# A change to a kernel

A Trainium2 kernel in raw Bass. Each change is traced through the code before it is run; then its result is given, and at the end why.

## The inputs

The reference program's inputs, by name, type and shape:

~~~text
L0_attn_inputs: float32 [32, 256, 128]
L0_attn_Wq: float32 [128, 64]
L0_attn_Wk: float32 [128, 64]
L0_attn_Wg1: float32 [128, 16]
L0_attn_Wg2: float32 [16, 64]
L0_attn_Wv: float32 [128, 128]
L0_attn_Wg: float32 [128, 128]
L0_attn_bg: float32 [128]
L0_attn_Wo: float32 [128, 128]
L0_ffn_router_w: float32 [8, 128]
L0_ffn_w1: float32 [8, 128, 256]
L0_ffn_w2: float32 [8, 256, 128]
~~~

## The kernel

This version passes the check below. Parts that the changes do not touch are left out, as marked.

~~~python
from contextlib import ExitStack
import concourse.bass as bass
from concourse import mybir
ALU = mybir.AluOpType
ACT = mybir.ActivationFunctionType
AX_X = mybir.AxisListType.X
F32 = mybir.dt.float32
F16 = mybir.dt.float16
U32 = mybir.dt.uint32
P = 128
TILES = 4
TOK = TILES * P
HEADS, DK, DV = 16, 4, 8
KW = HEADS * DK
SW = HEADS * DK * DV
EXPERTS = 8
FH = 2
GATE_NORM = 16.0
EPS = 1e-5
CQ, CK, CG, CR, CV, CO, CW = 0, 64, 128, 192, 200, 328, 456
def gla_moe_kernel(nc, x, Wq, Wk, Wg1, Wg2, Wv, Wg, bg, Wo, router_w, w1, w2, out):
    blocks = x.shape[0] * x.shape[1] // TOK
    assert blocks % 2 == 0 and blocks >= 6
    xb = x.rearrange("(n s) (c p) d -> n p (s c) d", s=2, p=P)
    ob = out.rearrange("(n s) (c p) d -> n p (s c) d", s=2, p=P)
    with ExitStack() as ctx:
        def sb(name, shape, dt=F32):
            return ctx.enter_context(nc.sbuf_tensor(name, shape, dt))
        def sem(name):
            return ctx.enter_context(nc.semaphore(name))
        def ps(name):
            return ctx.enter_context(nc.psum_tensor(name, [P, 512], F32))
        h_ps = [ps(f"h_ps{i}") for i in range(2)]
        y_ps = [ps(f"y_ps{i}") for i in range(2)]
        proj_ps = ps("proj_ps")
        state_ps = [ps(f"state_ps{i}") for i in range(2)]
        turn_ps = ps("turn_ps")
# ... lines 38 to 45 left out
        vmean = sb("vmean", [P, HEADS])
        bg_row, ones_row, bias = sb("bg_row", [1, P]), sb("ones_row", [1, P]), sb("bias", [P, P])
        ident, tri, first_half = sb("ident", [P, P]), sb("tri", [P, P]), sb("first_half", [P, P])
        second_half, last_row, decay_sum = sb("second_half", [P, P]), sb("last_row", [P, P]), sb("decay_sum", [P, P])
        expert_no = sb("expert_no", [P, TILES, EXPERTS])
        minus_half = sb("minus_half", [P, TILES * HEADS])
        x_in = [sb(f"x_in{i}", [P, TILES, P]) for i in range(2)]
        x_res = [sb(f"x_res{i}", [P, TILES, P]) for i in range(2)]
        y_out = [sb(f"y_out{i}", [P, TILES, P]) for i in range(2)]
        acc = [sb(f"acc{i}", [P, TILES, P]) for i in range(2)]
        attn = [sb(f"attn{i}", [P, TOK]) for i in range(2)]
# ... lines 57 to 65 stand in the diff
        xn = sb("xn", [P, TILES, P])
        kg_neg, kg_exp, kg_ln, log_g = (sb(n, [P, TILES, KW]) for n in ("kg_neg", "kg_exp", "kg_ln", "log_g"))
        e_pos, e_neg = sb("e_pos", [P, TILES, KW]), sb("e_neg", [P, TILES, KW])
        top, top_no = sb("top", [P, TILES, 8]), sb("top_no", [P, TILES, 8], U32)
        top_nof, gap, gap_t = sb("top_nof", [P, TILES, 8]), sb("gap", [P, TILES]), sb("gap_t", [P, TILES])
        p1, p2 = sb("p1", [P, TILES]), sb("p2", [P, TILES])
        pick1, pick2 = sb("pick1", [P, TILES, EXPERTS]), sb("pick2", [P, TILES, EXPERTS])
        kv = [sb(f"kv{i}", [P, SW]) for i in range(4)]
        carry = [sb(f"carry{i}", [P, SW]) for i in range(2)]
# ... lines 75 to 81 stand in the diff
        sil_t, fin1, fin2 = (sb(n, [P, TOK]) for n in ("sil_t", "fin1", "fin2"))
        h_act = [sb(f"h_act{i}", [P, TOK]) for i in range(2)]
        h_hi = [sb(f"h_hi{i}", [P, TOK], F16) for i in range(4)]
# ... lines 85 to 91 stand in the diff
        ln_step, rstd_done, xn_done = sem("ln_step"), sem("rstd_done"), sem("xn_done")
        xt_turned, xt_hi_done, xt_lo_done = sem("xt_turned"), sem("xt_hi_done"), sem("xt_lo_done")
        proj_done, proj_copied = sem("proj_done"), sem("proj_copied")
# ... lines 95 to 126 stand in the diff
            sp.dma_start(x_in[0][:, :, :], xb[0]).then_inc(x_loaded[0], 16)
            for dst, src in ((wall[:, CQ:CQ + KW], Wq), (wall[:, CK:CK + KW], Wk), (wall[:, CV:CV + P], Wv),
                             (wall[:, CO:CO + P], Wg), (wg1_in[:, :], Wg1), (wg2_in[:, :], Wg2),
                             (router_in[:, :], router_w), (wo[:, :], Wo),
                             (bg_row[:, :], bg.rearrange("(a n) -> a n", a=1))):
# ... lines 132 to 159 stand in the diff
            made = 0
            for m, v in ((ident, 0.0), (tri, 1.0), (first_half, 1.0), (second_half, 1.0), (last_row, 1.0),
                         (carry[0], 0.0), (carry[1], 0.0), (minus_half, -0.5)):
                pool.memset(m[:, :], v).then_inc(consts, 1)
                made += 1
            for e in range(EXPERTS):
# ... lines 166 to 168 left out
            for m, op, base, rows, cols, fill in (
                    (ident, ALU.not_equal, 0, 1, -1, 1.0),
                    (tri, ALU.is_ge, 0, -1, 1, 0.0),
                    (first_half, ALU.is_ge, P // 2 - 1, -1, 0, 0.0),
                    (second_half, ALU.is_ge, -(P // 2), 1, 0, 0.0),
# ... lines 174 to 227 stand in the diff
                for f in range(FH):
# ... lines 229 to 300 stand in the diff
            dve.tensor_reduce(vmean[:, :], wall[:, CV:CV + P].rearrange("p (h v) -> p h v", v=DV), AX_X,
                              ALU.add).then_inc(wprep, 1)
            dve.tensor_scalar(wall[:, CK:CK + KW], wall[:, CK:CK + KW], DK ** -0.5, None, ALU.mult).then_inc(wprep, 1)
            dve.wait_ge(wprep_pe, 1)
            dve.tensor_copy(wg1_t[:, :], turn_ps[0:16, 0:P]).then_inc(wprep, 1)
            dve.tensor_copy(wall[:, CR:CR + EXPERTS], turn_ps[:, P:P + EXPERTS]).then_inc(wprep, 1)
            dve.tensor_copy(bias[:, :], turn_ps[:, 2 * P:3 * P]).then_inc(wprep, 1)
            dve.wait_ge(wprep, 5)
            vv = wall[:, CV:CV + P].rearrange("p (h v) -> p h v", v=DV)
            dve.scalar_tensor_tensor(out=vv, in0=vmean[:, :].rearrange("p (h a) -> p h a", a=1).broadcast_to([P, HEADS, DV]),
                                     scalar=-1.0 / DV, in1=vv, op0=ALU.mult, op1=ALU.add).then_inc(wprep, 1)
# ... lines 312 to 327 left out
            def layer_norm(n, half, par):
                wait(dve, x_loaded[par], 16 * (half + 1))
                wait(dve, ln_step, 3 * n - 1)
                wait(dve, xn_done, n)
                wait(dve, rstd_done, n)
                for j in range(TILES):
                    i = dve.bn_stats(stats[:, j, :], x_in[par][:, j, :])
                i.then_inc(ln_step, 1)
                wait(dve, ln_step, 3 * n + 1)
                dve.sem_inc(dve_past, 1)
                for j in range(TILES):
                    i = dve.bn_aggr(moments[:, j, :], stats[:, j, :])
                i.then_inc(ln_step, 1)
                wait(dve, ln_step, 3 * n + 2)
                dve.tensor_scalar(var_eps[:, :], moments[:, :, 1], EPS, None, ALU.add).then_inc(ln_step, 1)
            def normalise(n, half, par):
                wait(dve, rstd_done, n + 1)
                wait(dve, xt_turned, n)
                for j in range(TILES):
                    i = dve.tensor_scalar(xn[:, j, :], x_in[par][:, j, :], moments[:, j, 0:1], rstd[:, j:j + 1],
                                          ALU.subtract, ALU.mult)
                i.then_inc(xn_done, 1)
            def x_low(n, par):
                wait(dve, xt_hi_done, n + 1)
                dve.tensor_tensor(xt_lo[par][:, :], turn_ps[:, :], xt_hi[par][:, :], ALU.subtract).then_inc(xt_lo_done, 1)
            def router(n, par):
# ... lines 354 to 378 left out
                for pick, pk in ((pick1, p1), (pick2, p2)):
                    i = dve.tensor_tensor(pick[:, :, :], pick[:, :, :],
                                          pk[:, :].rearrange("p (t a) -> p t a", a=1).broadcast_to([P, TILES, EXPERTS]), ALU.mult)
                i.then_inc(router_step, 1)
                wait(dve, router_step, 5 * n + 5)
                wait(dve, added, 8 * (n - 1))
                dve.tensor_tensor(mix[par][:, :, :], pick1[:, :, :], pick2[:, :, :], ALU.add).then_inc(mix_done, 1)
            def log_gate(n, par):
                wait(dve, kg_ln_done, n + 1)
                wait(dve, decay_done, n)
                dve.scalar_tensor_tensor(out=log_g[:, :, :], in0=proj[par][:, :, CG:CG + KW], scalar=0.0,
                                         in1=kg_ln[:, :, :], op0=ALU.min, op1=ALU.subtract).then_inc(log_g_done, 1)
            ORDER = (0, 2, 1, 3)
# ... lines 392 to 398 stand in the diff
            def read_state(b, bp, i):
# ... lines 400 to 406 stand in the diff
            def sum_keys(b, bp, i):
                j = ORDER[i]
                wait(dve, qs_done, 4 * b + i + 1)
                if i == 0:
                    wait(dve, o_n_done, b)
                dve.tensor_reduce(o[:, j, :].rearrange("p (h v) -> p h v", h=HEADS),
                                  qs[i % 2][:, :].rearrange("p (h k v) -> p h v k", h=HEADS, k=DK), AX_X,
# ... lines 414 to 420 stand in the diff
                dve.tensor_scalar(o_ve[:, :], o_var[:, :], 4.0 / DV, 4.0 * EPS, ALU.mult,
                                  ALU.add).then_inc(o_ve_done, 1)
            def gate_silu(b):
                wait(dve, gate_t_done, b + 1)
                wait(dve, go_done, b)
                dve.scalar_tensor_tensor(out=gate[:, :, :], in0=gate_t[:, :, :], scalar=1.0, in1=gate_in[:, :, :],
                                         op0=ALU.add, op1=ALU.mult).then_inc(gate_done, 1)
            def gated(b):
                wait(dve, o_r_done, b + 1)
                wait(dve, go_done, b)
                dve.tensor_tensor(o_n[:, :, :].rearrange("p t (h v) -> p (t h) v", v=DV),
                                  o[:, :, :].rearrange("p t (h v) -> p (t h) v", v=DV),
                                  o_r[:, :].rearrange("p (h a) -> p h a", a=1).broadcast_to([P, TILES * HEADS, DV]),
                                  ALU.mult).then_inc(o_n_done, 1)
                wait(dve, o_n_done, b + 1)
                wait(dve, gate_done, b + 1)
                wait(dve, go_turned, b)
                dve.tensor_tensor(go[:, :, :], o_n[:, :, :], gate[:, :, :], ALU.mult).then_inc(go_done, 1)
# ... lines 439 to 445 stand in the diff
            def add_expert(b, bp, e):
                wait(dve, down_done, 8 * b + e + 1)
                if e == 0:
                    wait(dve, mix_done, b + 1)
                    wait(dve, fin1_done, b - 1)
                else:
                    wait(dve, added, 8 * b + e)
# ... lines 453 to 460 left out
            def finish(b, bh, bp):
                wait(dve, attn_done, b + 1)
                wait(dve, out_done, b)
                wait(dve, added, 8 * b + 8)
                dve.tensor_tensor(fin1[:, :], acc[bp][:, :, :].rearrange("p t d -> p (t d)"), attn[bp][:, :],
                                  ALU.mult).then_inc(fin1_done, 1)
                wait(dve, fin1_done, b + 1)
                wait(dve, sil_done, b + 1)
                dve.scalar_tensor_tensor(out=fin2[:, :], in0=sil_t[:, :], scalar=1.0, in1=fin1[:, :], op0=ALU.add,
                                         op1=ALU.mult).then_inc(fin2_done, 1)
                wait(dve, fin2_done, b + 1)
                wait(dve, res_loaded[bp], 16 * (bh + 1))
                wait(dve, stored[bp], 16 * bh)
# ... lines 474 to 528 stand in the diff
            pe.wait_ge(ones_made, 1)
            pe.wait_ge(w_small, 16 * 9)
            pe.transpose(turn_ps[0:16, 0:P], wg1_in[:, :], ident[:, :])
            pe.transpose(turn_ps[:, P:P + EXPERTS], router_in[:, :], ident[0:EXPERTS, 0:EXPERTS])
            pe.matmul(turn_ps[:, 2 * P:3 * P], ones_row[:, :], bg_row[:, :], start=True, stop=True).then_inc(wprep_pe, 1)
            pe.wait_ge(wprep, 5)
            pe.matmul(proj_ps[:, 0:KW], wg1_t[:, :], wg2_in[:, :], start=True, stop=True).then_inc(wprep_pe, 1)
            pe.wait_ge(split_done, 1)
            def three(dst, a_hi, a_lo, b_hi, b_lo, start=True, stop=True):
                pe.matmul(dst, a_hi, b_hi, start=start, stop=False)
                pe.matmul(dst, a_hi, b_lo, start=False, stop=False)
                return pe.matmul(dst, a_lo, b_hi, start=False, stop=stop)
            def up(b, bp, e):
                if e == 0:
                    wait(pe, xt_lo_done, b + 1)
                    if isinstance(b, int) and b == 0:
                        pe.wait_ge(split_done, 3)
                for f in range(FH):
                    h = 2 * e + f
                    wait(pe, gelu_done, 16 * b + h - 1)
                    c = slice(f * P, (f + 1) * P)
                    three(h_ps[f][:, :], w1_hi[:, e, c], w1_lo[:, e, c], xt_hi[bp][:, :],
                          xt_lo[bp][:, :]).then_inc(up_done, 1)
            def down(b, e):
                wait(pe, lo_done, 16 * b + 2 * e + 2)
                wait(pe, added, 8 * b + e - 1)
                for j in range(TILES):
                    c = slice(j * P, (j + 1) * P)
                    for f in range(FH):
                        h = (2 * e + f) % 4
                        i = three(y_ps[e % 2][:, c], h_hi[h][:, c], h_lo[h][:, c], w2_hi[:, e, f, :],
                                  w2_lo[:, e, f, :], start=(f == 0), stop=(f == FH - 1))
                i.then_inc(down_done, 1)
            def project(n, par, j):
                if j == 0:
                    wait(pe, xt_lo_done, n + 1)
                    wait(pe, e_done, 3 * n)
                else:
                    wait(pe, proj_copied, 4 * n + j)
                c = slice(j * P, (j + 1) * P)
                three(proj_ps[:, 0:CW], xt_hi[par][:, c], xt_lo[par][:, c], wall_hi[:, :],
                      wall_lo[:, :]).then_inc(proj_done, 1)
            def states(b, i, j):
                wait(pe, kv_done, 4 * b + i + 1)
                s = j // 2
                if i < 2:
                    wait(pe, qs_done, 4 * (b - 1) + i + 3)
                    pe.matmul(state_ps[s][:, :], tri[:, :], kv[j][:, :], start=True, stop=True).then_inc(state_done, 1)
                else:
                    wait(pe, qs_done, 4 * b + i - 1)
                    wait(pe, carry_done, 2 * b + s + 1)
# ... lines 580 to 633 stand in the diff
def kernel(**inputs):
    import numpy as _np
    import concourse.bacc as _bacc
# ... lines 637 to 651 left out
~~~

## The check

Each version is built for the chip and then run in the instruction-level simulator with its race detector on. The run must end, and the outputs must be finite and agree with the reference within bounds. A version can fail by a data race, a semaphore race, a deadlock, NaN or inf, wrong values, a read of memory that it has not written, or a refusal by the build. The simulator fills memory that was never written with NaN and refuses most reads of bytes that still belong to an earlier tile.

## Change 1, to the kernel above

~~~diff
--- before.py
+++ after.py
@@ -57,9 +57,7 @@
         xt_hi = [sb(f"xt_hi{i}", [P, TOK], F16) for i in range(2)]
         xt_lo = [sb(f"xt_lo{i}", [P, TOK], F16) for i in range(2)]
         proj = [sb(f"proj{i}", [P, TILES, CW]) for i in range(2)]
-        q_dec = [sb(f"q_dec{i}", [P, TILES, KW]) for i in range(2)]
-        k_dec = [sb(f"k_dec{i}", [P, TILES, KW]) for i in range(2)]
-        carry_dec = [sb(f"carry_dec{i}", [P, 2, KW]) for i in range(2)]
+        q_dec, k_dec, carry_dec = sb("q_dec", [P, TILES, KW]), sb("k_dec", [P, TILES, KW]), sb("carry_dec", [P, 2, KW])
         mix = [sb(f"mix{i}", [P, TILES, EXPERTS]) for i in range(2)]
         stats, moments = sb("stats", [P, TILES, 6]), sb("moments", [P, TILES, 2])
         var_eps, rstd = sb("var_eps", [P, TILES]), sb("rstd", [P, TILES])
@@ -75,7 +73,7 @@
         qs = [sb(f"qs{i}", [P, SW]) for i in range(2)]
         o, o_sq = sb("o", [P, TILES, P]), sb("o_sq", [P, TILES, P])
         o_var, o_r = sb("o_var", [P, TILES * HEADS]), sb("o_r", [P, TILES * HEADS])
-        o_ve = sb("o_ve", [P, TILES * HEADS])
+        o_ve, o_ln = sb("o_ve", [P, TILES * HEADS]), sb("o_ln", [P, TILES * HEADS])
         gate_in, gate_t, gate = (sb(n, [P, TILES, P]) for n in ("gate_in", "gate_t", "gate"))
         o_n, go = sb("o_n", [P, TILES, P]), sb("go", [P, TILES, P])
         go_t = sb("go_t", [P, TOK])
@@ -85,7 +83,7 @@
         h_lo = [sb(f"h_lo{i}", [P, TOK], F16) for i in range(4)]
         w_small, w_moe, consts, ones_made = sem("w_small"), sem("w_moe"), sem("consts"), sem("ones_made")
         wprep, wprep_pe, split_done = sem("wprep"), sem("wprep_pe"), sem("split_done")
-        dve_past, pool_past = sem("dve_past"), sem("pool_past")
+        dve_past = sem("dve_past")
         x_loaded = [sem(f"x_loaded{i}") for i in range(2)]
         res_loaded = [sem(f"res_loaded{i}") for i in range(2)]
         stored = [sem(f"stored{i}") for i in range(2)]
@@ -95,32 +93,32 @@
         router_step, gap_done, gap_t_done, mix_done = sem("router_step"), sem("gap_done"), sem("gap_t_done"), sem("mix_done")
         kg_neg_done, kg_exp_done, kg_ln_done, log_g_done = (
             sem("kg_neg_done"), sem("kg_exp_done"), sem("kg_ln_done"), sem("log_g_done"))
-        decay_done, e_done, qk_done = sem("decay_done"), sem("e_done"), sem("qk_done")
+        decay_done, e_done, q_done, k_done = sem("decay_done"), sem("e_done"), sem("q_done"), sem("k_done")
         kv_done, state_done, carry_done = sem("kv_done"), sem("state_done"), sem("carry_done")
-        qs_done, o_done, o_sq_done, o_var_done, o_ve_done, o_r_done = (
-            sem("qs_done"), sem("o_done"), sem("o_sq_done"), sem("o_var_done"), sem("o_ve_done"), sem("o_r_done"))
+        qs_done, o_done, o_sq_done, o_var_done, o_ve_done, o_ln_done, o_r_done = (
+            sem("qs_done"), sem("o_done"), sem("o_sq_done"), sem("o_var_done"), sem("o_ve_done"), sem("o_ln_done"),
+            sem("o_r_done"))
         gate_in_done, gate_t_done, gate_done, o_n_done, go_done = (
             sem("gate_in_done"), sem("gate_t_done"), sem("gate_done"), sem("o_n_done"), sem("go_done"))
         go_turned, go_t_done, wo_done, attn_done = sem("go_turned"), sem("go_t_done"), sem("wo_done"), sem("attn_done")
-        up_done, gelu_done, hi_done, lo_done = sem("up_done"), sem("gelu_done"), sem("hi_done"), sem("lo_done")
+        up_done, gelu_done, lo_done = sem("up_done"), sem("gelu_done"), sem("lo_done")
         down_done, added = sem("down_done"), sem("added")
         sil_done, fin1_done, fin2_done, out_done = sem("sil_done"), sem("fin1_done"), sem("fin2_done"), sem("out_done")
         def wait(eng, s, value):
             if not isinstance(value, int) or value > 0:
                 eng.wait_ge(s, value)
-        def phases(eng, phase, tail):
+        def phases(eng, phase):
             def blk(pair, k):
                 return (2 * pair + k, pair + k // 2, k % 2)
-            phase(None, blk(0, 0), True)
-            phase(blk(0, 0), blk(0, 1), True)
-            phase(blk(0, 1), blk(1, 0), True)
-            phase(blk(1, 0), blk(1, 1), True)
+            phase(None, None, blk(0, 0))
+            phase(None, blk(0, 0), blk(0, 1))
+            phase(blk(0, 0), blk(0, 1), blk(0, 2))
+            phase(blk(0, 1), blk(0, 2), blk(0, 3))
             with eng.Fori(1, blocks // 2 - 1) as pair:
-                phase(blk(pair, 1), blk(pair, 2), True)
-                phase(blk(pair, 2), blk(pair, 3), True)
-            last = blk(0, blocks - 1)
-            phase(last, blk(0, blocks), False)
-            tail(last)
+                phase(blk(pair, 0), blk(pair, 1), blk(pair, 2))
+                phase(blk(pair, 1), blk(pair, 2), blk(pair, 3))
+            phase(blk(0, blocks - 2), blk(0, blocks - 1), None)
+            phase(blk(0, blocks - 1), None, None)
         block = ctx.enter_context(nc.Block())
         @block.sync
         def _(sp):
@@ -132,28 +130,27 @@
                 sp.dma_start(dst, src).then_inc(w_small, 16)
             sp.dma_start(w1_raw[:, :, :], w1.rearrange("e d f -> d e f")).then_inc(w_moe, 16)
             sp.dma_start(w2_raw[:, :, :, :], w2.rearrange("e (h p) d -> p e h d", p=P)).then_inc(w_moe, 16)
-            def phase(cur, nxt, more):
-                n, half, par = nxt
-                if more:
-                    if not (isinstance(n, int) and n == 0):
-                        wait(sp, xn_done, 1 * (n - 1))
-                        sp.dma_start(x_in[par][:, :, :], xb[n]).then_inc(x_loaded[par], 16)
+            def phase(prv, cur, nxt):
+                if nxt is not None and not (isinstance(nxt[0], int) and nxt[0] == 0):
+                    n, half, par = nxt
+                    wait(sp, xn_done, n - 1)
+                    sp.dma_start(x_in[par][:, :, :], xb[n]).then_inc(x_loaded[par], 16)
                 if cur is not None:
                     b, bh, bp = cur
                     wait(sp, out_done, b - 1)
                     sp.dma_start(x_res[bp][:, :, :], xb[b]).then_inc(res_loaded[bp], 16)
-                    store((n - 2, half - 1, par))
+                if prv is not None:
+                    store((prv[0] - 1, prv[1] - 1 + prv[2], 1 - prv[2]))
             def store(blk):
                 b, bh, bp = blk
                 if isinstance(b, int) and b < 0:
                     return
                 wait(sp, out_done, b + 1)
                 sp.dma_start(ob[b], y_out[bp][:, :, :]).then_inc(stored[bp], 16)
-            def tail(blk):
-                store(blk)
-                sp.wait_ge(stored[0], 16 * (blocks // 2))
-                sp.wait_ge(stored[1], 16 * (blocks // 2))
-            phases(sp, phase, tail)
+            phases(sp, phase)
+            store((blocks - 1, blocks // 2 - 1, 1))
+            sp.wait_ge(stored[0], 16 * (blocks // 2))
+            sp.wait_ge(stored[1], 16 * (blocks // 2))
         @block.gpsimd
         def _(pool):
             pool.memset(ones_row[:, :], 1.0).then_inc(ones_made, 1)
@@ -174,54 +171,38 @@
                     (last_row, ALU.is_ge, 1 - P, 1, 0, 0.0)):
                 pool.affine_select(out=m[:, :], in_=m[:, :], compare_op=op, fill=fill, base=base,
                                    pattern=[[cols, P]], channel_multiplier=rows).then_inc(consts, 1)
-            def hi(b, bp, e):
-                for f in range(FH):
-                    h = 2 * e + f
-                    wait(pool, gelu_done, 16 * b + h + 1)
-                    wait(pool, down_done, 8 * b + e - 1)
-                    pool.sem_inc(pool_past, 1)
-                    pool.tensor_copy(h_hi[h % 4][:, :], h_act[f][:, :]).then_inc(hi_done, 1)
             def outer(b, bp, j):
-                wait(pool, qk_done, 2 * b + 2)
-                wait(pool, state_done, 4 * (b - 1) + 4)
-                kk = k_dec[bp][:, j, :].rearrange("p (h k a) -> p h k a", h=HEADS, a=1).broadcast_to([P, HEADS, DK, DV])
+                if j == 0:
+                    wait(pool, k_done, b + 1)
+                    wait(pool, state_done, 4 * b)
+                kk = k_dec[:, j, :].rearrange("p (h k a) -> p h k a", h=HEADS, a=1).broadcast_to([P, HEADS, DK, DV])
                 vv = proj[bp][:, j, CV:CV + P].rearrange("p (h a v) -> p h a v", h=HEADS, a=1).broadcast_to([P, HEADS, DK, DV])
                 pool.tensor_tensor(kv[j][:, :].rearrange("p (h k v) -> p h k v", h=HEADS, k=DK), kk, vv,
                                    ALU.mult).then_inc(kv_done, 1)
-            def phase(cur, nxt, more):
-                n, half, par = nxt
-                for e in range(EXPERTS):
-                    if cur is not None:
-                        b, bh, bp = cur
-                        if e == 0:
-                            outer(b, bp, 0)
-                            outer(b, bp, 2)
-                        if e == 1:
-                            outer(b, bp, 1)
-                            outer(b, bp, 3)
-                            wait(pool, gate_done, b)
-                            pool.tensor_tensor(gate_in[:, :, :], proj[bp][:, :, CO:CO + P],
-                                               bias[:, :].rearrange("p (a n) -> p a n", a=1).broadcast_to([P, TILES, P]),
-                                               ALU.add).then_inc(gate_in_done, 1)
-                        hi(b, bp, e)
-                    if more and e == 0:
-                        wait(pool, ln_step, 3 * n + 3)
-                        wait(pool, xn_done, n)
-                        pool.tensor_tensor(rstd[:, :], var_eps[:, :], minus_half[:, 0:TILES],
-                                           ALU.pow).then_inc(rstd_done, 1)
-                    if more and e == 6:
-                        wait(pool, e_done, 3 * n + 3)
-                        wait(pool, qs_done, 4 * (n - 1))
-                        wait(pool, kv_done, 4 * (n - 1))
-                        pool.tensor_tensor(q_dec[par][:, :, :], proj[par][:, :, CQ:CQ + KW], e_pos[:, :, :],
-                                           ALU.mult).then_inc(qk_done, 1)
-                        pool.tensor_tensor(k_dec[par][:, :, :], proj[par][:, :, CK:CK + KW], e_neg[:, :, :],
-                                           ALU.mult).then_inc(qk_done, 1)
-                    if cur is not None and e == 5:
-                        wait(pool, o_ve_done, b + 1)
-                        wait(pool, o_n_done, b)
-                        pool.tensor_tensor(o_r[:, :], o_ve[:, :], minus_half[:, :], ALU.pow).then_inc(o_r_done, 1)
-            phases(pool, phase, lambda blk: None)
+            def phase(prv, cur, nxt):
+                if nxt is not None:
+                    n, half, par = nxt
+                    wait(pool, ln_step, 3 * n + 3)
+                    wait(pool, xn_done, n)
+                    pool.tensor_tensor(rstd[:, :], var_eps[:, :], minus_half[:, 0:TILES],
+                                       ALU.pow).then_inc(rstd_done, 1)
+                if cur is not None:
+                    b, bh, bp = cur
+                    wait(pool, e_done, 3 * b + 3)
+                    wait(pool, qs_done, 4 * b)
+                    pool.tensor_tensor(k_dec[:, :, :], proj[bp][:, :, CK:CK + KW], e_neg[:, :, :],
+                                       ALU.mult).then_inc(k_done, 1)
+                    outer(b, bp, 0)
+                    outer(b, bp, 2)
+                    pool.tensor_tensor(q_dec[:, :, :], proj[bp][:, :, CQ:CQ + KW], e_pos[:, :, :],
+                                       ALU.mult).then_inc(q_done, 1)
+                    outer(b, bp, 1)
+                    outer(b, bp, 3)
+                    wait(pool, gate_done, b)
+                    pool.tensor_tensor(gate_in[:, :, :], proj[bp][:, :, CO:CO + P],
+                                       bias[:, :].rearrange("p (a n) -> p a n", a=1).broadcast_to([P, TILES, P]),
+                                       ALU.add).then_inc(gate_in_done, 1)
+            phases(pool, phase)
         @block.scalar
         def _(act):
             def gelu(b, e):
@@ -229,72 +210,89 @@
                     h = 2 * e + f
                     wait(act, up_done, 16 * b + h + 1)
                     wait(act, lo_done, 16 * b + h - 1)
+                    wait(act, down_done, 8 * b + e - 1)
+                    act.activation(h_hi[h % 4][:, :], h_ps[f][:, :], ACT.Gelu)
                     act.activation(h_act[f][:, :], h_ps[f][:, :], ACT.Gelu).then_inc(gelu_done, 1)
-            def silu_tanh(b, bp):
-                wait(act, added, 8 * b + 8)
-                wait(act, fin2_done, b)
-                act.activation(sil_t[:, :], acc[bp][:, :, :].rearrange("p t d -> p (t d)"), ACT.Tanh,
-                               scale=0.5).then_inc(sil_done, 1)
-            def phase(cur, nxt, more):
-                n, half, par = nxt
+            def phase(prv, cur, nxt):
                 for e in range(EXPERTS):
                     if cur is not None:
+                        gelu(cur[0], e)
+                    if nxt is not None:
+                        n, half, par = nxt
+                        if e == 1:
+                            wait(act, xt_turned, n + 1)
+                            wait(act, up_done, 16 * (n - 1))
+                            wait(act, proj_done, 4 * (n - 1))
+                            act.activation(xt_hi[par][:, :], turn_ps[:, :], ACT.Copy).then_inc(xt_hi_done, 1)
+                        if e in (2, 3):
+                            for j in (2 * e - 4, 2 * e - 3):
+                                wait(act, proj_done, 4 * n + j + 1)
+                                if j == 0:
+                                    wait(act, gate_in_done, n - 1)
+                                    wait(act, kv_done, 4 * (n - 1))
+                                    wait(act, mix_done, n - 1)
+                                    wait(act, q_done, n - 1)
+                                    wait(act, log_g_done, n - 1)
+                                act.activation(proj[par][:, j, :], proj_ps[:, 0:CW], ACT.Copy).then_inc(proj_copied, 1)
+                        if e == 4:
+                            wait(act, gap_done, n + 1)
+                            wait(act, router_step, 5 * n - 1)
+                            act.activation(gap_t[:, :], gap[:, :], ACT.Tanh, scale=0.5).then_inc(gap_t_done, 1)
+                    if e == 4:
+                        act.preload_act_table_set("natural_log_exp_and_others")
+                    if e == 4 and cur is not None:
                         b, bh, bp = cur
-                        gelu(b, e)
-                        if e == 1 and not (isinstance(b, int) and b == 0):
-                            silu_tanh(b - 1, 1 - bp)
-                        if e == 2:
-                            wait(act, gate_in_done, b + 1)
-                            wait(act, gate_done, b)
-                            act.activation(gate_t[:, :, :], gate_in[:, :, :], ACT.Tanh, scale=0.5).then_inc(gate_t_done, 1)
-                        if e == 4:
-                            wait(act, o_done, 4 * b + 4)
-                            wait(act, o_var_done, b)
-                            act.activation(o_sq[:, :, :], o[:, :, :], ACT.Square).then_inc(o_sq_done, 1)
-                        if e == 6:
-                            wait(act, go_turned, b + 1)
-                            wait(act, wo_done, b)
-                            act.activation(go_t[:, :], turn_ps[:, :], ACT.Copy).then_inc(go_t_done, 1)
-                        if e == 7:
-                            wait(act, wo_done, b + 1)
-                            wait(act, fin1_done, b - 1)
-                            act.activation(attn[bp][:, :], turn_ps[:, :], ACT.Copy).then_inc(attn_done, 1)
-                    if more and e == 1:
-                        wait(act, xt_turned, n + 1)
-                        wait(act, up_done, 16 * (n - 1))
-                        wait(act, proj_done, 4 * (n - 1))
-                        act.activation(xt_hi[par][:, :], turn_ps[:, :], ACT.Copy).then_inc(xt_hi_done, 1)
-                    if more and e in (2, 3):
-                        for j in (2 * e - 4, 2 * e - 3):
-                            wait(act, proj_done, 4 * n + j + 1)
-                            if j == 0:
-                                wait(act, kv_done, 4 * (n - 1))
-                                wait(act, gate_in_done, n - 1)
-                                wait(act, mix_done, n - 1)
-                                wait(act, qk_done, 2 * (n - 1))
-                                wait(act, log_g_done, n - 1)
-                            act.activation(proj[par][:, j, :], proj_ps[:, 0:CW], ACT.Copy).then_inc(proj_copied, 1)
-                    if more and e == 4:
-                        wait(act, gap_done, n + 1)
-                        wait(act, router_step, 5 * n - 1)
-                        act.activation(gap_t[:, :], gap[:, :], ACT.Tanh, scale=0.5).then_inc(gap_t_done, 1)
+                        wait(act, decay_done, b + 1)
+                        wait(act, q_done, b)
+                        wait(act, carry_done, 2 * b)
+                        dec = proj_ps[:, 0:TILES * KW].rearrange("p (t k) -> p t k", t=TILES)
+                        act.activation(e_neg[:, :, :], dec, ACT.Exp, scale=-1.0 / GATE_NORM).then_inc(e_done, 1)
+                        act.activation(e_pos[:, :, :], dec, ACT.Exp, scale=1.0 / GATE_NORM).then_inc(e_done, 1)
+                        act.activation(carry_dec[:, :, :],
+                                       proj_ps[:, TILES * KW:(TILES + 2) * KW].rearrange("p (s k) -> p s k", s=2),
+                                       ACT.Exp, scale=1.0 / GATE_NORM).then_inc(e_done, 1)
+                    if e == 4 and prv is not None:
+                        m = prv[0]
+                        wait(act, o_ve_done, m + 1)
+                        wait(act, o_r_done, m)
+                        act.activation(o_ln[:, :], o_ve[:, :], ACT.Ln).then_inc(o_ln_done, 1)
+                    if e == 4 and nxt is not None:
                         wait(act, kg_neg_done, n + 1)
                         wait(act, kg_ln_done, n)
                         act.activation(kg_exp[:, :, :], kg_neg[:, :, :], ACT.Exp).then_inc(kg_exp_done, 1)
+                    if e == 4 and prv is not None:
+                        wait(act, o_ln_done, m + 1)
+                        wait(act, o_n_done, m)
+                        act.activation(o_r[:, :], o_ln[:, :], ACT.Exp, scale=-0.5).then_inc(o_r_done, 1)
+                    if e == 4 and nxt is not None:
                         wait(act, kg_exp_done, n + 1)
                         wait(act, log_g_done, n)
                         act.activation(kg_ln[:, :, :], kg_exp[:, :, :], ACT.Ln, bias=1.0).then_inc(kg_ln_done, 1)
-                    if more and e == 6:
-                        wait(act, decay_done, n + 1)
-                        wait(act, qk_done, 2 * n)
-                        wait(act, carry_done, 2 * (n - 1))
-                        dec = proj_ps[:, 0:TILES * KW].rearrange("p (t k) -> p t k", t=TILES)
-                        act.activation(e_pos[:, :, :], dec, ACT.Exp, scale=1.0 / GATE_NORM).then_inc(e_done, 1)
-                        act.activation(e_neg[:, :, :], dec, ACT.Exp, scale=-1.0 / GATE_NORM).then_inc(e_done, 1)
-                        act.activation(carry_dec[par][:, :, :],
-                                       proj_ps[:, TILES * KW:(TILES + 2) * KW].rearrange("p (s k) -> p s k", s=2),
-                                       ACT.Exp, scale=1.0 / GATE_NORM).then_inc(e_done, 1)
-            phases(act, phase, lambda blk: silu_tanh(blk[0], blk[2]))
+                    if cur is not None and e == 7:
+                        b = cur[0]
+                        wait(act, gate_in_done, b + 1)
+                        wait(act, gate_done, b)
+                        act.activation(gate_t[:, :, :], gate_in[:, :, :], ACT.Tanh, scale=0.5).then_inc(gate_t_done, 1)
+                    if prv is not None:
+                        m, mh, mp = prv
+                        if e == 1:
+                            wait(act, o_done, 4 * m + 4)
+                            wait(act, o_var_done, m)
+                            act.activation(o_sq[:, :, :], o[:, :, :], ACT.Square).then_inc(o_sq_done, 1)
+                        if e == 6:
+                            wait(act, go_turned, m + 1)
+                            wait(act, wo_done, m)
+                            act.activation(go_t[:, :], turn_ps[:, :], ACT.Copy).then_inc(go_t_done, 1)
+                        if e == 2:
+                            wait(act, added, 8 * m + 8)
+                            wait(act, fin2_done, m)
+                            act.activation(sil_t[:, :], acc[mp][:, :, :].rearrange("p t d -> p (t d)"), ACT.Tanh,
+                                           scale=0.5).then_inc(sil_done, 1)
+                        if e == 7:
+                            wait(act, wo_done, m + 1)
+                            wait(act, fin1_done, m - 1)
+                            act.activation(attn[mp][:, :], turn_ps[:, :], ACT.Copy).then_inc(attn_done, 1)
+            phases(act, phase)
         @block.vector
         def _(dve):
             dve.wait_ge(w_small, 16 * 9)
@@ -392,7 +390,7 @@
             def carry_on(b, bp, s):
                 wait(dve, state_done, 4 * b + s + 1)
                 wait(dve, state_done, 4 * (b - 1) + 4)
-                dd = carry_dec[bp][96:P, s, :].rearrange("p (h k a) -> p h k a", h=HEADS, a=1).broadcast_to([P - 96, HEADS, DK, DV])
+                dd = carry_dec[96:P, s, :].rearrange("p (h k a) -> p h k a", h=HEADS, a=1).broadcast_to([P - 96, HEADS, DK, DV])
                 dve.tensor_tensor(carry[s][96:P, :].rearrange("p (h k v) -> p h k v", h=HEADS, k=DK),
                                   state_ps[s][96:P, :].rearrange("p (h k v) -> p h k v", h=HEADS, k=DK), dd,
                                   ALU.mult).then_inc(carry_done, 1)
@@ -400,7 +398,8 @@
                 j = ORDER[i]
                 wait(dve, o_done, 4 * b + i - 1)
                 wait(dve, state_done, 4 * b + i + 1)
-                qq = q_dec[bp][:, j, :].rearrange("p (h k a) -> p h k a", h=HEADS, a=1).broadcast_to([P, HEADS, DK, DV])
+                wait(dve, q_done, b + 1)
+                qq = q_dec[:, j, :].rearrange("p (h k a) -> p h k a", h=HEADS, a=1).broadcast_to([P, HEADS, DK, DV])
                 dve.tensor_tensor(qs[i % 2][:, :].rearrange("p (h k v) -> p h k v", h=HEADS, k=DK),
                                   state_ps[j // 2][:, :].rearrange("p (h k v) -> p h k v", h=HEADS, k=DK), qq,
                                   ALU.mult).then_inc(qs_done, 1)
@@ -414,7 +413,7 @@
                                   ALU.add).then_inc(o_done, 1)
             def head_var(b):
                 wait(dve, o_sq_done, b + 1)
-                wait(dve, o_r_done, b)
+                wait(dve, o_ln_done, b)
                 dve.tensor_reduce(o_var[:, :], o_sq[:, :, :].rearrange("p t (h v) -> p (t h) v", v=DV), AX_X,
                                   ALU.add).then_inc(o_var_done, 1)
                 wait(dve, o_var_done, b + 1)
@@ -439,7 +438,7 @@
             def low(b, e):
                 for f in range(FH):
                     h = 2 * e + f
-                    wait(dve, hi_done, 16 * b + h + 1)
+                    wait(dve, gelu_done, 16 * b + h + 1)
                     wait(dve, down_done, 8 * b + e - 1)
                     dve.tensor_tensor(h_lo[h % 4][:, :], h_act[f][:, :], h_hi[h % 4][:, :],
                                       ALU.subtract).then_inc(lo_done, 1)
@@ -474,55 +473,56 @@
                 dve.scalar_tensor_tensor(out=y_out[bp][:, :, :].rearrange("p t d -> p (t d)"), in0=fin2[:, :],
                                          scalar=0.5, in1=x_res[bp][:, :, :].rearrange("p t d -> p (t d)"),
                                          op0=ALU.mult, op1=ALU.add).then_inc(out_done, 1)
-            def phase(cur, nxt, more):
-                n, half, par = nxt
+            def phase(prv, cur, nxt):
                 for e in range(EXPERTS):
-                    if more and e == 0:
-                        layer_norm(n, half, par)
+                    if nxt is not None and e == 0:
+                        layer_norm(*nxt)
+                    if prv is not None and e == 0:
+                        m, mh, mp = prv
+                        if not (isinstance(m, int) and m == 0):
+                            finish(m - 1, mh - 1 + mp, 1 - mp)
                     if cur is not None:
                         b, bh, bp = cur
-                        first = isinstance(b, int) and b == 0
                         low(b, e)
                         if e:
                             add_expert(b, bp, e - 1)
-                        elif not first:
-                            add_expert(b - 1, 1 - bp, EXPERTS - 1)
+                    if prv is not None and e == 0:
+                        add_expert(m, mp, EXPERTS - 1)
+                    if nxt is not None:
+                        n, half, par = nxt
+                        if e == 0:
+                            normalise(n, half, par)
                         if e == 1:
+                            x_low(n, par)
+                        if e == 4:
+                            router(n, par)
+                        if e == 5:
+                            log_gate(n, par)
+                    if prv is not None:
+                        if e == 0:
+                            sum_keys(m, mp, 2)
+                            sum_keys(m, mp, 3)
+                        if e == 1:
+                            gate_silu(m)
+                        if e == 2:
+                            head_var(m)
+                        if e == 5:
+                            gated(m)
+                    if cur is not None:
+                        if e == 6:
                             carry_on(b, bp, 0)
                             carry_on(b, bp, 1)
                             read_state(b, bp, 0)
                             read_state(b, bp, 1)
-                        if e == 2:
+                        if e == 7:
                             sum_keys(b, bp, 0)
                             sum_keys(b, bp, 1)
-                            if not first:
-                                finish(b - 1, bh - 1 + bp, 1 - bp)
-                        if e == 3:
                             read_state(b, bp, 2)
                             read_state(b, bp, 3)
-                            sum_keys(b, bp, 2)
-                            sum_keys(b, bp, 3)
-                        if e == 4:
-                            gate_silu(b)
-                        if e == 5:
-                            head_var(b)
-                        if e == 6:
-                            gated(b)
-                    elif e == 4:
+                    elif e == 4 and nxt is not None:
                         split_moe()
-                    if more and e == 0:
-                        normalise(n, half, par)
-                    if more and e == 1:
-                        x_low(n, par)
-                    if more and e == 4:
-                        router(n, par)
-                    if more and e == 5:
-                        log_gate(n, par)
-            def tail(blk):
-                b, bh, bp = blk
-                add_expert(b, bp, EXPERTS - 1)
-                finish(b, bh, bp)
-            phases(dve, phase, tail)
+            phases(dve, phase)
+            finish(blocks - 1, blocks // 2 - 1, 1)
         @block.tensor
         def _(pe):
             pe.wait_ge(consts, 16 + 5)
@@ -580,54 +580,56 @@
                     pe.matmul(state_ps[s][:, :], tri[:, :], kv[j][:, :], start=True, stop=False)
                     pe.matmul(state_ps[s][:, :], last_row[:, :], carry[s][:, :], start=False,
                               stop=True).then_inc(state_done, 1)
-            def phase(cur, nxt, more):
-                n, half, par = nxt
+            def phase(prv, cur, nxt):
                 for e in range(EXPERTS):
                     if cur is not None:
-                        b, bh, bp = cur
-                        up(b, bp, e)
-                        if e == 1:
+                        up(cur[0], cur[2], e)
+                    if nxt is not None and e == 1:
+                        n, half, par = nxt
+                        wait(pe, xn_done, n + 1)
+                        wait(pe, attn_done, n - 2)
+                        for j in range(TILES):
+                            i = pe.transpose(turn_ps[:, j * P:(j + 1) * P], xn[:, j, :], ident[:, :])
+                        i.then_inc(xt_turned, 1)
+                    if nxt is not None and e in (2, 3):
+                        project(n, par, 2 * e - 4)
+                        project(n, par, 2 * e - 3)
+                    if cur is not None:
+                        b = cur[0]
+                        if e == 4:
+                            wait(pe, log_g_done, b + 1)
+                            wait(pe, proj_copied, 4 * b + (8 if nxt is not None else 4))
+                            pe.matmul(proj_ps[:, 0:TILES * KW], decay_sum[:, :],
+                                      log_g[:, :, :].rearrange("p t k -> p (t k)"), start=True, stop=True)
+                            dst = proj_ps[:, TILES * KW:(TILES + 2) * KW].rearrange("p (s k) -> p s k", s=2)
+                            pe.matmul(dst, second_half[:, :], log_g[:, 0:TILES:2, :], start=True, stop=False)
+                            pe.matmul(dst, first_half[:, :], log_g[:, 1:TILES:2, :], start=False,
+                                      stop=True).then_inc(decay_done, 1)
+                        if e:
+                            down(b, e - 1)
+                        if e == 6:
                             states(b, 0, 0)
                             states(b, 1, 2)
-                        if e == 2:
+                        if e == 7:
                             states(b, 2, 1)
                             states(b, 3, 3)
+                    if prv is not None:
+                        m = prv[0]
+                        if e == 0:
+                            down(m, EXPERTS - 1)
+                        if e == 6:
+                            wait(pe, go_done, m + 1)
+                            wait(pe, xt_lo_done, m + (3 if nxt is not None else 2 if cur is not None else 1))
+                            for j in range(TILES):
+                                i = pe.transpose(turn_ps[:, j * P:(j + 1) * P], go[:, j, :], ident[:, :])
+                            i.then_inc(go_turned, 1)
                         if e == 7:
-                            wait(pe, go_t_done, b + 1)
+                            wait(pe, go_t_done, m + 1)
                             for j in range(TILES):
                                 c = slice(j * P, (j + 1) * P)
                                 i = pe.matmul(turn_ps[:, c], go_t[:, c], wo[:, :], start=True, stop=True)
                             i.then_inc(wo_done, 1)
-                    if more and e == 1:
-                        wait(pe, xn_done, n + 1)
-                        wait(pe, attn_done, n - 1)
-                        for j in range(TILES):
-                            i = pe.transpose(turn_ps[:, j * P:(j + 1) * P], xn[:, j, :], ident[:, :])
-                        i.then_inc(xt_turned, 1)
-                    if more and e in (2, 3):
-                        project(n, par, 2 * e - 4)
-                        project(n, par, 2 * e - 3)
-                    if more and e == 6:
-                        wait(pe, log_g_done, n + 1)
-                        wait(pe, proj_copied, 4 * n + 4)
-                        pe.matmul(proj_ps[:, 0:TILES * KW], decay_sum[:, :],
-                                  log_g[:, :, :].rearrange("p t k -> p (t k)"), start=True, stop=True)
-                        dst = proj_ps[:, TILES * KW:(TILES + 2) * KW].rearrange("p (s k) -> p s k", s=2)
-                        pe.matmul(dst, second_half[:, :], log_g[:, 0:TILES:2, :], start=True, stop=False)
-                        pe.matmul(dst, first_half[:, :], log_g[:, 1:TILES:2, :], start=False,
-                                  stop=True).then_inc(decay_done, 1)
-                    if cur is not None:
-                        if e:
-                            down(b, e - 1)
-                        elif not (isinstance(b, int) and b == 0):
-                            down(b - 1, EXPERTS - 1)
-                        if e == 6:
-                            wait(pe, go_done, b + 1)
-                            wait(pe, xt_lo_done, b + (2 if more else 1))
-                            for j in range(TILES):
-                                i = pe.transpose(turn_ps[:, j * P:(j + 1) * P], go[:, j, :], ident[:, :])
-                            i.then_inc(go_turned, 1)
-            phases(pe, phase, lambda blk: down(blk[0], EXPERTS - 1))
+            phases(pe, phase)
 _INS = ['L0_attn_inputs', 'L0_attn_Wq', 'L0_attn_Wk', 'L0_attn_Wg1', 'L0_attn_Wg2', 'L0_attn_Wv', 'L0_attn_Wg',
         'L0_attn_bg', 'L0_attn_Wo', 'L0_ffn_router_w', 'L0_ffn_w1', 'L0_ffn_w2']
 _OUTS = [((32, 256, 128), 'float32')]
~~~

### Trace

1. Hunks in order.
 - Buffers: `q_dec`, `k_dec`, `carry_dec` go from two copies to one; `o_ln` is new.
 - Semaphores: `pool_past`, `hi_done`, `qk_done` go; `q_done`, `k_done`, `o_ln_done` come.
 - `phases` now passes `(prv, cur, nxt)`, a three-deep pipeline with no tail.
 - SP: loads, residual loads and stores are re-indexed.
 - Pool: `hi` and the `o_r` pow go; k_dec, outer, q_dec, outer, gate_in run under `cur`.
 - ACT: Gelu is written twice (`h_hi` F16, `h_act`); decay Exp moves to `cur`; Ln/Exp make `o_r`; table preload.
 - DVE: `carry_dec`/`q_dec` reads, `head_var` and `low` waits, new phase order.
 - PE: decay at e=4 of `cur`, states at e=6 and 7, `go` transposes and `wo` under `prv`.

2. Block indices. Phases are (N,N,0), (N,0,1), (0,1,2), (1,2,3); `blk(0,2)` = (2,1,0) and `blk(0,3)` = (3,1,1). The loop runs pair = 1 to blocks//2-2: (2,3,4),(3,4,5) first, ending with nxt = blocks-1. Then (blocks-2, blocks-1, N) and (blocks-1, N, N). Each block occurs once in each role.

3. SP. In phase (0,1,2), x(2) waits `xn_done>=1`, the reader of x_in[0] for block 0. `store((prv[0]-1, prv[1]-1+prv[2], 1-prv[2]))` stores m-1: m=1 gives (0,0,0), m=2 gives (1,0,1). At prv=blocks-1 it stores blocks-2, and the trailing line stores the last. Residual b waits `out_done, b-1`, so block b-2 is finished. For b=2 this needs out_done 1, from `finish(0)`, which DVE issues in phase (1,2,3). SP is ahead of that: in phase (1,2,3) SP loads x(3) before res(2), but res(2) comes in that same phase when cur=2. Phase (1,2,3) on SP: x(3) waits xn_done 2, met earlier; res(2) waits finish(0), at e=0 there; store(0) follows. `finish(0)` needs res(0), issued when cur=0. No cycle.

4. DVE order in phase (m,b,n): layer_norm(n), finish(m-1), low(b,0), add_expert(m,7), normalise(n), sum_keys(m,2), sum_keys(m,3). `finish(m-1)` needs attn_done m, sil_done m: both ACT in the preceding phase at e=7 and e=2. sil(m-1) there waits `added` 8(m-1)+8, from add_expert(m-1,7) at that phase's e=0. Those close. `layer_norm(n)` waits x_loaded(n): SP for n waits only xn_done n-1, but SP has a blocking queue: before x(n) it did res(b-1) and store of (m-1)-1 = m-2, whose finish is in the preceding DVE phase. No cycle.

5. Does `low(b,0)` wait for Gelu, and Gelu for `up(b,0)`? up(b,0) waits xt_lo_done b+1, done one phase earlier at e=1. Gelu h=0 waits `lo_done, 16b-1`, lo 15 of the previous block, and `down_done, 8b-1`, i.e. down(b-1,6). PE issues down(b-1,6) at e=7 of the previous phase. h_hi[h%4] was last read by expert e-2; `down_done >= 8b+e-1` covers it. The first Gelu writes h_hi with no increment, the second carries it. ACT queues are strict FIFO by the Trainium skill's PSUM page, and the increment comes on the second instruction's completion, so h_hi is written before `gelu_done`. DVE's readers of h_hi and PE's (via `lo_done`) are ordered. F16 lies in SBUF; h_ps[f] is read twice; PE's next overwrite waits `gelu_done, 16b+h-1`, after the second read.

6. Decay. log_gate(n) is at DVE e=5 when nxt=n; PE decay(b) is at e=4 of the next phase. It overwrites proj_ps; project(n) for e=2,3 precedes it, so `proj_copied >= 4b+8` is right with nxt, 4b+4 without. project(n,0) waits `e_done, 3n`: the decay of b=n-1 must be done, yet decay(b=n-1) is issued at e=4 of the same phase, after project(n,·) at e=2. In phase (N,0,1): project(1,0) waits e_done >= 3. e_done increments come from the Exps of block 0 at ACT e=4 of this phase, after `wait(act, decay_done, 1)`, set by PE's decay(0), which sits behind project(1,0) in PE's in-order queue. Is `project` changed by the diff? The listed `project` shows `wait(pe, e_done, 3 * n)` and no hunk touches it; the hunk before `states` begins after it. In the old code decay(n) was at e=6 of the phase whose nxt=n, so e_done 3n counted earlier blocks 0 to n-1. Now it counts a block whose decay comes later.

7. Can anything else raise e_done? The only increments are the three Exps in ACT's phase under `e == 4 and cur is not None`, with `wait(act, decay_done, b + 1)`. In phase (N,N,0), cur is None, so e_done stays 0; project(0,0) waits 0 and passes. In phase (N,0,1) PE: up(0,0), up(0,1), transposes, up(0,2), then project(1,0) waits e_done>=3. `decay_done` comes only from the matmul at e=4, later in the same `pe` program. ACT itself stops at e=2 on proj_done 5. PE's waits are queued in program order, so PE never passes. The cycle is PE project(1,0) → ACT Exp(0) → PE decay(0) → behind project(1,0).

8. Does a hunk boundary hide an edit to `project`? The diff's last two hunks are at 474 and 580; line numbering shifts by +1 at 473→474 and the PE hunk starts at 580→580, so the lines between them, `project` among them, are as printed. The shift check: the 474 hunk has old length 55, new 56, giving +1 net, which takes −1 to 0. No unlisted edit.

9. Other places, briefly. Single k_dec: Pool rewrites it after its own outers of the previous block; state_done at 4b orders kv readers. The write itself waits `qs_done, 4b`, which transitively follows kv. q_dec: readers read_state, covered by qs_done 4b. carry_dec: ACT waits carry_done 2b. `o_ln` is written by Ln before its Exp read under o_ln_done. None of these is met before step 7's stall.

10. Weighing: the wait in `project` is unsatisfiable at n=1 on every schedule, with no memory fault certain before it. The forecast is a hang in the second phase, found as a deadlock.

Verdict before the run: it deadlocks (chance of passing: 3 in 100).

### Result

The version deadlocked.

~~~text
DeadlockException: Deadlock detected!
simulate(): machine quiescent with 49 timeline(s) still parked — deadlock:
  core 0 I-1339: parked on SemWait { wait: SyncWait { sync_type: semaphore, id: 156, ant_name: Some("down_done"), wait_mode: sem_ge_imm, wait_value: Some(2), wait_reg: None }, receive_overhead_ns: 11 }
  core 0 I-167: parked on SemWait { wait: SyncWait { sync_type: semaphore, id: 131, ant_name: Some("e_done"), wait_mode: sem_ge_imm, wait_value: Some(3), wait_reg: None }, receive_overhead_ns: 35 }
  core 0 I-2791: parked on SemWait { wait: SyncWait { sync_type: semaphore, id: 131, ant_name: Some("e_done"), wait_mode: sem_ge_imm, wait_value: Some(3), wait_reg: None }, receive_overhead_ns: 29 }
[cut]
~~~

## Trying a fix

Steps 6 and 7 found this: `project(1, 0)` and Pool's `k_dec` write each wait for `e_done` 3, matching both such parked waits; `down_done` 2 fits `add_expert(0, ..., 1)`. The rest is cut. The repair must count Exps through block n-2 and keep the preceding `proj_ps` copy ordered.

~~~diff
--- before.py
+++ after.py
@@ -563,7 +563,6 @@
                 if j == 0:
                     wait(pe, xt_lo_done, n + 1)
-                    wait(pe, e_done, 3 * n)
-                else:
-                    wait(pe, proj_copied, 4 * n + j)
+                    wait(pe, e_done, 3 * (n - 1))
+                wait(pe, proj_copied, 4 * n + j)
                 c = slice(j * P, (j + 1) * P)
                 three(proj_ps[:, 0:CW], xt_hi[par][:, c], xt_lo[par][:, c], wall_hi[:, :],
~~~

At `project(n, par, 0)`, PE has issued decay through block n-2, so `3 * (n - 1)` is reachable and protects its Exp reads. The unconditional `proj_copied` wait covers block n-1's last copy, including n = 1, where no decay precedes it. Both counts come from earlier phases, so neither closes a cycle. The other printed waits retrace without a loop; a fault resting on left-out lines is the remaining risk. Chance of passing: 86 in 100.

The patched version passed the check.

The pass confirms that no second fault shows in the check; the patched version was not run on a chip. The patch cures the cycle and leaves the new pipeline whole. Its `proj_copied` wait for j=0 repeats existing order: for n of 2 or more decay(n-2) waited for `4 * n`, and at n=1 the `xt_lo_done` wait follows ACT's block 0 copies through its queue.

## Why change 1 failed

What protected `wait(pe, e_done, 3 * n)` before the change was placement: PE issued decay(n) in the phase whose `nxt` was n, so at `project(n, ...)` the decays of blocks 0 to n-1 were already past.

The rule comes from the code: an in-order program cannot wait for its own later instruction. The Trainium skill's page on debugging hangs lists unsatisfiable semaphore waits as a cause, so a chip would hang too (not run).

The trace in hindsight. Steps 6 and 7 decided it. Step 7's list of PE work omits down(0, 0), which runs at e=1 and changes nothing.

Step 8 is false in "shifts by +1 at 473→474": the header reads `-474,55 +473,56`, a shift of −1 before the hunk and 0 after, as its later words have it. Step 6's "the hunk before `states` begins after it" is also wrong: the hunk ahead of `project` ends at old line 528, and the next begins at 580, inside `states`; `project` is untouched all the same.

Step 5's claim that the first Gelu's `h_hi` write lands before `gelu_done` is sound: ACT's queue is strict FIFO and the increment comes on the second instruction's completion. The patched version keeps that code, and the checker accepts it; it was not run on a chip. The ACT queue order likewise ties block 0's last copy out of `proj_ps` to `xt_hi_done`; there the patched version's `proj_copied` wait states the order directly.

To carry over. When a change moves a producer to a later pipeline phase, recount each unchanged wait on its semaphore against the program order of the waiting engine, starting at the first trip with a positive wait value.
